# A change to a kernel

A Trainium2 kernel in raw Bass. Each change is traced through the code before it is run; then its result is given, and at the end why.

## The inputs

From the reference program:

~~~python
kernel_name = 'mk_flamingo_gated_d2_seqx_r4_b286a4'
~~~

The reference program's inputs, by name, type and shape:

~~~text
x: float32 [4, 1024, 256]
ctx_1024: float32 [4, 77, 256]
mask_BxS_ff1: float32 [4, 1024]
mask_BxS2_ik0: int32 [4, 77]
g_xattn: float32 [2]
g_ffn: float32 [2]
L0_xattn_Ws: float32 [256, 256]
L0_xattn_W: float32 [256, 256]
L0_xattn_w: float32 [256, 1]
L0_xattn_b: float32 [1, 256]
L0_xattn_Wcw: float32 [1, 256]
L0_xattn_bcw: float32 [1]
L0_xattn_Wcb: float32 [1, 256]
L0_xattn_bcb: float32 [1]
L0_ffn_W: float32 [256, 256]
L0_ffn_b: float32 [256]
L0_ffn_lora_down: float32 [4, 100]
L0_ffn_lora_up: float32 [50, 4]
L0_ffn_down_aux: float32 [100, 256]
L0_ffn_up_aux: float32 [256, 50]
L1_xattn_Wq: float32 [256, 256]
L1_xattn_bq: float32 [256]
L1_xattn_Wk: float32 [256, 256]
L1_xattn_bk: float32 [256]
L1_xattn_Wv: float32 [256, 256]
L1_xattn_bv: float32 [256]
L1_xattn_Wo: float32 [256, 256]
L1_xattn_bo: float32 [256]
L1_ffn_router_w: float32 [16, 256]
L1_ffn_bias: float32 [16]
L1_ffn_gate_w: float32 [16, 256, 256]
L1_ffn_up_w: float32 [16, 256, 256]
L1_ffn_down_w: float32 [16, 256, 256]
L1_ffn_sh_gate_w: float32 [256, 512]
L1_ffn_sh_up_w: float32 [256, 512]
L1_ffn_sh_down_w: float32 [512, 256]
~~~

## The kernel

This version passes the check below. Parts that the changes do not touch are left out, as marked.

~~~python
from contextlib import ExitStack
from dataclasses import dataclass
import numpy as np
import concourse.bass as bass
from concourse import mybir
F32 = mybir.dt.float32
F16 = mybir.dt.float16
I32 = mybir.dt.int32
ALU = mybir.AluOpType
ACT = mybir.ActivationFunctionType
AX = mybir.AxisListType.X
P = 128
D = 256
KC = D // P
B, S, TXT = 4, 1024, 77
TOK = 512
NT = TOK // P
STEPS = B * S // TOK
HALVES = S // TOK
# ... lines 20 to 23 left out
PCH = -(-PAIRS // P)
ROWS = [min(P, PAIRS - P * k) for k in range(PCH)]
GRP = -(-TXT // 4)
SL = 4 * GRP
E, NG, EPG, TOPG, TOPK = 16, 4, 4, 2, 4
EX = E + 2
# ... lines 30 to 32 left out
HRING = 8
SETS = 2 * GRP
SLOTS = 3 * EX
SOFT, FILM, KV, KVN, X1, LN2, LN2T, LIN, LN3, LN3T, QPROJ, PEAK, PEAKT, SCORES, PV, OT, WO, LN4, LN4T, ROUTE = (
    1, 4, 6, 5, 8, 9, 12, 14, 15, 18, 20, 22, 30, (31, 36), (35, 41), 42, 44, 45, 48, 50)
PEAK_SLOTS = [PEAK + u for u in range(NT * KC)]
SCORE_SLOTS = [first + k // 2 for first in SCORES for k in range(PCH)]
# ... lines 40 to 46 stand in the diff
BUSY1 = (2, 5, LN2T, PEAK, PEAK + 2, PEAK + 4, PEAK + 6, SCORES[0], SCORES[0] + 1, SCORES[0] + 2, SCORES[1] + 1)
TANH_SLOTS, TANH_SLOTS1 = ([i for i in range(1, SLOTS - 2) if i not in busy][:SETS] for busy in (BUSY, BUSY1))
KV0 = 20
class Tile:
    def __init__(self, t):
        self.t, self.half = t, t % HALVES
    def at(self, per, k):
        return self.t * per + k
    def batch_at(self, per, k):
        return self.t // HALVES * per + k
    def batch(self):
        return self.t // HALVES
GROUPS = STEPS // 2
CHUNKS = 2 * NT
BLOCKS = 48
NPAIR = BLOCKS // 2
ROWS_G = BLOCKS * P
WORDS = NPAIR
PLACE = 4
# ... lines 66 to 74 stand in the diff
    at: int
    routed: bool
    tile: int = 0
    e: int = 0
    f: int = 0
    g: int = 0
    pair: int = 0
    r: int = 0
    entries: tuple = ()
    y_ps: tuple = ()
# ... lines 85 to 115 stand in the diff
        entries += len(v.entries)
        v.y_before = y_used
        if v.routed or v.f:
# ... lines 119 to 130 left out
UNITS = plan()
START = {v.at: v for v in UNITS}
OF_R = {v.r: v for v in UNITS if v.routed}
OF_S = {(v.tile, v.e, v.f): v for v in UNITS if not v.routed}
ENTRIES = [(v, b) for v in UNITS for b in range(len(v.entries))]
# ... lines 136 to 139 left out
def entry_free(n):
    v, b = ENTRIES[n]
    return v.y_ps[b] if v.routed else v.y_ps[1]
# ... lines 143 to 155 left out
        self.eng, self.sem, self.n = eng, sem, 0
    def link(self, ins):
        ins.then_inc(self.sem, 1)
        self.n += 1
        self.eng.wait_ge(self.sem, self.n)
def build(nc, a, out):
    ctx = ExitStack()
    with ctx:
        ctx.enter_context(nc.allow_non_contiguous_dma(reason="small vectors and matrices, once"))
        def sb(name, shape, dt=F32):
            return ctx.enter_context(nc.sbuf_tensor(name, shape, dt))
        def sem(name):
            return ctx.enter_context(nc.semaphore(name))
        gate_hi, gate_lo, up_hi, up_lo = (sb(n, [P, EX, KC, D], F16) for n in
                                          ("gate_hi", "gate_lo", "up_hi", "up_lo"))
        down_dram = nc.dram_tensor("down_split", [EX, P, 2 * KC * D], F16, kind="Internal").ap()
# ... lines 172 to 178 stand in the diff
        RWh, RWl = sb("RWh", [P, KC, E], F16), sb("RWl", [P, KC, E], F16)
        ident = sb("ident", [P, P])
        head_mask = sb("head_mask", [P, HC, TXT], F16)
        pair_mask = sb("pair_mask", [P, PCH, HC, DH], F16)
        head_sel = sb("head_sel", [P, KC, HC, TXT], F16)
# ... lines 184 to 190 stand in the diff
        text_mask = sb("text_mask", [P, B, SL])
        ctxT_hi, ctxT_lo = sb("ctxT_hi", [P, KC, B * TXT], F16), sb("ctxT_lo", [P, KC, B * TXT], F16)
        gains = sb("gains", [P, 4])
        bcol = sb("bcol", [P, KC])
        bq, bk = sb("bq", [P, KC]), sb("bk", [P, KC])
        wc_cols = sb("wc_cols", [P, 2, KC])
        bc_row = sb("bc_row", [P, 2])
# ... lines 198 to 205 stand in the diff
        stats, norm = sb("stats", [P, NT, 6]), sb("norm", [P, 2, NT])
        veps, dif, nwt = sb("veps", [P, NT]), sb("dif", [P, NT]), sb("nwt", [P, NT])
        K_hi, K_lo = sb("K_hi", [P, KC, PAIRS], F16), sb("K_lo", [P, KC, PAIRS], F16)
        V_hi = sb("V_hi", [P, PCH, KC, P + HC], F16)
        V_lo = sb("V_lo", [P, PCH, KC, P], F16)
        qT_hi, qT_lo = sb("qT_hi", [P, KC, TOK], F16), sb("qT_lo", [P, KC, TOK], F16)
# ... lines 212 to 215 left out
        film = sb("film", [P, 2, NT])
# ... lines 217 to 223 stand in the diff
        before = sb("before", [P, P], F16)
        ones = sb("ones", [P, P], F16)
        iota = sb("iota", [P, BLOCKS])
# ... lines 227 to 234 stand in the diff
        Ws = x_flat[:, 0:512].rearrange("p (k d) -> p k d", k=KC)
        ctx_rows = x_flat[:, 512:1536].rearrange("p (b d) -> p b d", b=B)
        ctxT = work[:, 0:KC * B * TXT].rearrange("p (k t) -> p k t", k=KC)
# ... lines 238 to 254 left out
        half = PCH * TOK // 2
# ... lines 256 to 266 left out
        pick_w = xn_flat[:, TOPK * P:2 * TOPK * P].rearrange("p (k c e) -> p k c e", k=TOPK, c=CHUNKS)
        p0 = 2 * PAIRS
        over = work[:, p0:p0 + E * 8].rearrange("p (e j) -> p e j", e=E)
        lows = work[:, p0 + 128:p0 + 384].rearrange("p (e f) -> p e f", e=E)
        dest = work[:, p0 + 384:p0 + 512].rearrange("p (c e) -> p c e", c=CHUNKS)
# ... lines 272 to 282 stand in the diff
        down_tmp = [(hid_hi, hid_lo, n) for n in range(4)]
        psF = ctx.enter_context(nc.psum_tensor("psF", [P, 3, 512], F32))
# ... lines 285 to 290 left out
        xscan_loaded = sem("xscan_loaded")
        part_stored = [sem("part_stored0"), sem("part_stored1")]
        xc_loaded = [sem("xc_loaded0"), sem("xc_loaded1")]
        xc_stored = [sem("xc_stored0"), sem("xc_stored1")]
        gathered, added, final_stored = sem("gathered"), sem("added"), sem("final_stored")
        last_gathered = [sem(f"last_gathered{n}") for n in range(CHUNKS)]
        last_added = sem("last_added")
        xs_hi, xs_done = sem("xs_hi"), sem("xs_done")
# ... lines 299 to 304 stand in the diff
        text_loaded, wc_loaded, lora_loaded, rows_loaded = (
            sem(n) for n in ("text_loaded", "wc_loaded", "lora_loaded", "rows_loaded"))
# ... lines 307 to 310 left out
        setup_pe, setup_dve, setup_act, setup_chain, pool_chain = (
            sem(n) for n in ("setup_pe", "setup_dve", "setup_act", "setup_chain", "pool_chain"))
        ctx8_ready, kv_ps, kv_hi, kv_lo, kv_chain = (
            sem(n) for n in ("ctx8_ready", "kv_ps", "kv_hi", "kv_lo", "kv_chain"))
        xn_scan, xT_scan, hi_scan, lo_scan = (sem(n) for n in ("xn_scan", "xT_scan", "hi_scan", "lo_scan"))
        feat_ready = sem("feat_ready")
# ... lines 317 to 322 left out
        h_ready = sem("h_ready")
        rho_part = sem("rho_part")
# ... lines 325 to 334 left out
        wo_ps = sem("wo_ps")
# ... lines 336 to 341 left out
        y_ps, y_used = sem("y_ps"), sem("y_used")
        down_loaded = [sem(f"down_loaded{n}") for n in range(4)]
        xv = a["x"].rearrange("b (h t p) d -> (b h) p t d", h=HALVES, p=P)
# ... lines 345 to 355 left out
        def run(prelude, slot):
# ... lines 357 to 362 left out
            for i in range(FINAL):
                slot(i, LAST + 1, None, None)
        def place_due(i, s):
# ... lines 366 to 374 stand in the diff
            return (st, i - KV) if st.half == 0 and st.t else (None, 0)
        def kv_parts(n):
# ... lines 377 to 379 left out
            m, rows = n - 4, ROWS[n - 4]
# ... lines 381 to 384 left out
        def _(sp):
            def load_x(st):
                if st.t >= 2:
                    sp.wait_ge(part_stored[st.half], st.batch_at(16, 0))
# ... lines 389 to 398 stand in the diff
            sp.dma_start(wcol[:, :], a["L0_xattn_w"].rearrange("(k p) o -> p (k o)", p=P)).then_inc(text_loaded, 16)
            sp.dma_start(bcol[:, :], a["L0_xattn_b"].rearrange("o (k p) -> p (k o)", p=P)).then_inc(text_loaded, 16)
            smalls = ["L0_xattn_W", "L0_ffn_W", "L1_xattn_Wk", "L1_xattn_Wv", "L1_xattn_Wq", "L1_xattn_Wo"]
            for n, name in enumerate(smalls):
                dst = small_stage[n].rearrange("p (k d) -> p k d", k=KC)
                sp.dma_start(dst, w256(a[name])).then_inc(small_loaded[n], 16)
# ... lines 405 to 414 left out
            for n, name in enumerate(("g_xattn", "g_ffn")):
                sp.dma_start(gains[:, 2 * n:2 * n + 2], a[name].partition_broadcast(P)).then_inc(rows_loaded, 16)
            for dst, name in ((bq, "L1_xattn_bq"), (bk, "L1_xattn_bk")):
                sp.dma_start(dst[:, :], a[name].rearrange("(k p) -> p k", p=P)).then_inc(rows_loaded, 16)
            for dst, name in ((b1_row, "L0_ffn_b"), (bo_row, "L1_xattn_bo"), (bv_row, "L1_xattn_bv"), (rbias, "L1_ffn_bias")):
                sp.dma_start(dst[:, :], a[name].partition_broadcast(P)).then_inc(rows_loaded, 16)
# ... lines 421 to 424 left out
            for n in range(len(staged) + RING):
                if n >= RING:
                    sp.wait_ge(split_done, n - RING + 1)
                    e, what = staged[n - RING]
                    if what == "down":
                        src = down_tmp[e % 4]
                        sp.dma_start(down_dram[e, :, 0:TOK], src[0][:, e % 4, :]).then_inc(down_stored[e % 4], 16)
                        sp.dma_start(down_dram[e, :, TOK:2 * TOK], src[1][:, e % 4, :]).then_inc(down_stored[e % 4], 16)
                if n < len(staged):
                    e, what = staged[n]
                    sp.dma_start(stage[n % RING].rearrange("p (k d) -> p k d", k=KC), expert(e, what)).then_inc(stage_loaded[n % RING], 16)
# ... lines 436 to 439 left out
            for rows in xs_dram:
                sp.dma_start(rows.rearrange("(n p) c -> p n c", p=P // 2),
                             zeros.to_broadcast([P // 2, ROWS_G // (P // 2), 2 * D])).then_inc(zero_filled, 16)
            def slot(i, s, sc, st):
                T = s * SLOTS + i
                v = began(T, -6)
                if v and v.routed:
                    if v.pair == 0:
                        sp.wait_ge(scattered, 16 * CHUNKS * TOPK * (v.g + 1))
                    if v.r >= XGRING:
                        sp.wait_ge(up_ps, OF_R[v.r - XGRING].n + 1)
                    sp.dma_start_transpose(xg[:, v.r % XGRING], xs_dram[v.g % 2][v.pair * 2 * P:(v.pair + 1) * 2 * P, :]).then_inc(
                        xg_loaded[v.r % XGRING], 16)
                v = began(T, 3)
                if v and v.entries:
# ... lines 455 to 458 left out
                    for b, n in enumerate(v.entries):
                        if n >= 4:
                            sp.wait_ge(y_ps, entry_free(n - 4))
                        dst = down[:, n % 4].rearrange("p a b c -> p (a b c)")
                        if v.routed:
                            e = sp.snap((word >> (4 * b)) & 15, min_val=0, max_val=E - 1)
                            src = down_dram[bass.ds(e, 1)].rearrange("o p n -> (o p) n")
# ... lines 466 to 477 stand in the diff
                    sp.wait_ge(y_used, OF_S[done.t, EX - 1, 1].y_used[1])
# ... lines 479 to 492 stand in the diff
                    sp.dma_start(ov[2 * g + c // NT][:, c % NT], xc[:, n % 2]).then_inc(xc_stored[n % 2], 16)
            run(None, slot)
            for c in range(CHUNKS):
                sp.wait_ge(last_added, c + 1)
                sp.dma_start(ov[2 * GROUPS - 2 + c // NT][:, c % NT], x[:, c // NT, c % NT]).then_inc(final_stored, 16)
            for n in range(2):
                sp.wait_ge(xc_stored[n], 16 * ((GROUPS - 1) * CHUNKS // 2))
            sp.wait_ge(final_stored, 16 * CHUNKS)
        @block.gpsimd
        def _(pool):
# ... lines 503 to 515 left out
            pool.affine_select(out=head_mask[:, :, :], in_=head_mask[:, :, :], compare_op=ALU.is_ge, fill=0.0,
                               base=DH - 1, pattern=[[DH, HC], [0, TXT]], channel_multiplier=-1).then_inc(consts, 1)
# ... lines 518 to 520 left out
            pool.affine_select(out=pair_mask[:, :, :, :], in_=pair_mask[:, :, :, :], compare_op=ALU.is_ge, fill=0.0,
                               base=TXT - 1, pattern=[[-P, PCH], [TXT, HC], [0, DH]], channel_multiplier=-1).then_inc(consts, 1)
# ... lines 523 to 537 left out
            def slot(i, s, sc, st):
                T = s * SLOTS + i
# ... lines 540 to 546 left out
                if v:
                    n = v.n % 4
                    pool.wait_ge(ghi_done, v.n + 1)
                    if v.n >= 4:
                        pool.wait_ge(y_ps, hid_free(UNITS[v.n - 4]))
                    pool.tensor_tensor(hid_lo[:, n], tile[:, n], hid_hi[:, n], ALU.subtract).then_inc(glo_done, 1)
                if st and i == XS:
                    mine = xs[:, st.half]
                    pool.wait_ge(xn_ready, st.at(3, 3))
                    if st.t >= 2:
                        pool.wait_ge(scattered, 16 * CHUNKS * TOPK * (st.t // 2))
                    pool.tensor_copy(mine[:, :, 0:D], xn[:, :, :]).then_inc(xs_hi, 1)
# ... lines 559 to 565 stand in the diff
                        if g < 2:
                            pool.wait_ge(zero_filled, 32)
# ... lines 568 to 576 stand in the diff
                    g, c, n = due
# ... lines 578 to 590 stand in the diff
                        pool.wait_ge(kv_hi, kst.batch_at(9, n + 1))
                        lo, hi, src = kv_parts(n)
                        pool.tensor_tensor(lo, src, hi, ALU.subtract).then_inc(kv_lo, 1)
                if st is None:
                    return
                for m in range(2 * PCH):
                    if i == SCORE_SLOTS[m]:
                        k, rows = m % PCH, ROWS[m % PCH]
                        pool.wait_ge(p_hi_ready, st.at(2 * PCH, m + 1))
                        pool.tensor_tensor(p_lo[0:rows, k], p32[0:rows, m % 2], p_hi[0:rows, k], ALU.subtract).then_inc(p_lo_ready, 1)
            run(None, slot)
            g = GROUPS - 1
            for m, count in enumerate(group_stored(g)):
                pool.wait_ge(y_stored[m], count)
# ... lines 605 to 611 stand in the diff
                for n, (lh, ll, rh, rl) in enumerate(terms):
# ... lines 613 to 616 left out
            def turn(out_, in_, rows=P):
                return pe.transpose(out_, in_, ident[0:rows, 0:rows])
# ... lines 619 to 624 left out
            def setup(part):
# ... lines 626 to 639 left out
                if part == 2:
                    pe.wait_ge(lora_loaded, 80)
                    pe.wait_ge(feat_ready, 2)
# ... lines 643 to 660 left out
            owners = {}
# ... lines 662 to 677 left out
            def gate(v):
# ... lines 679 to 689 left out
                    pe.wait_ge(lo_ready, Tile(v.tile).at(8, 8))
# ... lines 691 to 697 stand in the diff
                    if v.y_before:
# ... lines 699 to 717 stand in the diff
                width = CHUNKS * E
                pe.matmul(psF[:, 1, 0:width], before[:, :], chosen, start=True, stop=False)
                for c in range(1, CHUNKS):
                    pe.matmul(psF[:, 1, c * E:width], ones[:, :], chosen[:, 0:width - c * E], start=False, stop=c == CHUNKS - 1)
# ... lines 722 to 731 stand in the diff
                pe.wait_ge(h_ready, st.at(2 * TXT, 8 * g + (c + 1) * len(js)))
# ... lines 733 to 736 left out
                last.then_inc(rho_part, 1)
            def prelude(j, st):
                if j == NORM1T:
                    pe.wait_ge(xn_scan, st.at(1, 1))
                    if st.t == 1:
# ... lines 742 to 748 stand in the diff
                    if st.t == 0:
# ... lines 750 to 766 left out
            def slot(i, s, sc, st):
                T = s * SLOTS + i
# ... lines 769 to 789 left out
                if kst and 0 <= k0 < KVN:
# ... lines 791 to 799 left out
                    for n in range(2 * k0, min(2 * (k0 + 1), 9)):
# ... lines 801 to 807 left out
                        else:
                            m = n - 4
                            rows = ROWS[m]
# ... lines 811 to 866 left out
                for m in range(2 * PCH):
                    if i == SCORE_SLOTS[m]:
                        c, k, rows = m // PCH, m % PCH, ROWS[m % PCH]
# ... lines 870 to 875 left out
                        dst = psF[0:rows, k % 2]
# ... lines 877 to 882 left out
                if i in PV:
                    c = PV.index(i)
                    pe.wait_ge(p_lo_ready, st.at(2 * PCH, PCH * (c + 1)))
                    for t in range(NT):
                        cut, col = slice(t * P, (t + 1) * P), t % 2 * (P + HC)
                        for k in range(PCH):
                            rows = ROWS[k]
# ... lines 890 to 899 left out
                if i == WO:
                    pe.wait_ge(lo_ready, st.at(8, 6))
                    for t in range(NT):
# ... lines 903 to 905 left out
                        if t % 2:
                            last.then_inc(wo_ps, 1)
# ... lines 908 to 919 left out
        def _(act):
            def high_half(dst, ready, per, n, st, done, last=0):
                if on_dve(last, st):
                    return
                for c in range(KC):
                    act.wait_ge(ready, st.at(per, 2 * n + c + 1))
                    act.copy(dst[:, c], psF[:, c]).then_inc(done, 1)
            def prelude(j, st):
                if j == NORM1T:
                    high_half(xT_hi, xT_scan, 2, 0, st, hi_scan, last=2)
            def scan(i, st):
# ... lines 931 to 950 stand in the diff
                    scan(i, sc)
                v = began(T, 3)
                if v:
                    n = v.n % 4
                    act.wait_ge(g_done, v.n + 1)
                    if v.n >= 4:
                        act.wait_ge(y_ps, hid_free(UNITS[v.n - 4]))
# ... lines 958 to 961 left out
                if v:
# ... lines 963 to 972 left out
                    act.activation(tile[:, n], psG[:, v.n % 2], ACT.Tanh, scale=0.5).then_inc(tanh_done, 1)
# ... lines 974 to 996 left out
                for m in range(2 * PCH):
                    if i == SCORE_SLOTS[m]:
                        k, rows = m % PCH, ROWS[m % PCH]
# ... lines 1000 to 1015 left out
        def _(dve):
# ... lines 1017 to 1019 left out
            sn = Chain(dve, scan_chain)
            kv = Chain(dve, kv_chain)
            pl = Chain(dve, place_chain)
# ... lines 1023 to 1078 left out
            def split_expert(n):
                e, what = staged[n]
                dve.wait_ge(stage_loaded[n % RING], 16 * (n // RING + 1))
                if what == "down":
                    if e >= 4:
                        dve.wait_ge(down_stored[e % 4], 32 * (e // 4))
                    hi, lo, src = hid_hi[:, e % 4], hid_lo[:, e % 4], stage[n % RING]
                else:
                    hi, lo = (gate_hi, gate_lo) if what == "gate" else (up_hi, up_lo)
                    hi, lo, src = hi[:, e], lo[:, e], stage[n % RING].rearrange("p (k d) -> p k d", k=KC)
                split(su, hi, lo, src).then_inc(split_done, 1)
# ... lines 1090 to 1102 left out
            def inverse_root(ch, rstd):
                ch.link(dve.tensor_scalar(rstd.bitcast(I32), veps[:, :].bitcast(I32), -0.5, 1597463007.0,
                                          ALU.mult, ALU.add))
                for _ in range(3):
                    ch.link(dve.tensor_tensor(nwt[:, :], rstd, rstd, ALU.mult))
                    ch.link(dve.scalar_tensor_tensor(out=nwt[:, :], in0=nwt[:, :], scalar=-0.5, in1=veps[:, :],
# ... lines 1109 to 1118 stand in the diff
                for c in range(KC):
# ... lines 1120 to 1123 left out
                    dve.tensor_tensor(lo[:, c], psF[:, c], hi[:, c], ALU.subtract).then_inc(done, 1)
# ... lines 1125 to 1170 left out
            def choose(st):
# ... lines 1172 to 1174 left out
                dve.tensor_scalar(sel[:, mine], grank[:, mine], float(TOPK), None, ALU.is_lt).then_inc(sel_ready, 1)
# ... lines 1176 to 1183 left out
            def place(g):
# ... lines 1185 to 1187 left out
                dve.wait_ge(xs_done, 2 * g + 2)
# ... lines 1189 to 1198 left out
                pl.link(dve.tensor_tensor(fill, iota[0:1, :].unsqueeze(2).to_broadcast([1, BLOCKS, E]),
                                          past[0:1].unsqueeze(1).to_broadcast([1, BLOCKS, E]), ALU.is_ge))
                pl.link(dve.tensor_reduce(owner, fill, AX, ALU.add))
# ... lines 1202 to 1211 stand in the diff
                dve.wait_ge(pos_read, g + 1)
                for k in range(TOPK):
                    dve.scalar_tensor_tensor(out=pick[:, k], in0=grank[:, :, :], scalar=float(k), in1=dest,
                                             op0=ALU.is_equal, op1=ALU.mult)
                    last = dve.scalar_tensor_tensor(out=pick_w[:, k], in0=grank[:, :, :], scalar=float(k), in1=gw[:, :, :],
# ... lines 1217 to 1224 stand in the diff
                    dve.wait_ge(y_used, OF_S[v.tile, E, 1].y_used[b])
                for t in (2 * b, 2 * b + 1):
# ... lines 1227 to 1230 left out
            def keep_rows(v):
                dve.wait_ge(y_ps, v.y_ps[1])
# ... lines 1233 to 1239 stand in the diff
                return last
            def prelude(j, st):
                if j == NORM1:
# ... lines 1243 to 1251 stand in the diff
                    low_half(xT_hi, xT_lo, hi_scan, 2, 0, st, lo_scan, turned=xT_scan, last=2)
# ... lines 1253 to 1263 stand in the diff
                        setup((0, 3, 6, 10).index(i) + 2)
                    for n in range(len(staged) * i // (SLOTS - 3), min(len(staged) * (i + 1) // (SLOTS - 3), len(staged))):
                        split_expert(n)
            def slot(i, s, sc, st):
                T = s * SLOTS + i
# ... lines 1269 to 1285 left out
                if st and i == 0:
                    dve.wait_ge(rho_part, st.at(SETS, SETS))
# ... lines 1288 to 1291 left out
                    choose(ex)
# ... lines 1293 to 1304 stand in the diff
                    prelude(phase, nx)
                kst, k0 = kv_stage(i, sc, st)
# ... lines 1307 to 1313 left out
                if kst and 0 <= k0 < KVN:
                    for n in range(2 * k0, min(2 * (k0 + 1), 9)):
# ... lines 1316 to 1324 left out
                        else:
                            m, rows = n - 4, ROWS[n - 4]
# ... lines 1327 to 1403 left out
                for m in range(2 * PCH):
                    if i == SCORE_SLOTS[m]:
                        k, rows = m % PCH, ROWS[m % PCH]
# ... lines 1407 to 1455 left out
~~~

## The check

Each version is built for the chip and then run in the instruction-level simulator with its race detector on. The run must end, and the outputs must be finite and agree with the reference within bounds. A version can fail by a data race, a semaphore race, a deadlock, NaN or inf, wrong values, a read of memory that it has not written, or a refusal by the build. The simulator fills memory that was never written with NaN and refuses most reads of bytes that still belong to an earlier tile.

## Change 1, to the kernel above

~~~diff
--- before.py
+++ after.py
@@ -40,7 +40,7 @@
 ROUTE_SLOTS = [ROUTE, ROUTE + 2, ROUTE + 3]
 CHOOSE = 3
 NORM1, NORM1T, FEAT, COPY = 0, 3, 5, 6
-PRELUDE = [48, 49, 51, 53, 53]
+PRELUDE = [27, 29, 51, 52, 53]
 PRELUDE0 = [42, 43, 45, 47, 53]
 PHASES = [NORM1, NORM1 + 1, NORM1T, FEAT, COPY]
 BUSY = (LN2T, LN3T, QPROJ, SCORES[0], SCORES[0] + 1, SCORES[0] + 2, SCORES[1], SCORES[1] + 1, OT, LN4T, PRELUDE[2])
@@ -66,9 +66,11 @@
 XS = 47
 SCATTER = 5
 XGRING = 3
-COMB = 5
+COMB = 6
+COMB_STEPS = (7, 8, 10)
+RESIDENT = 9
 LAST = STEPS + 2
-FINAL = 8
+FINAL = 15
 @dataclass
 class Unit:
     n: int
@@ -85,31 +87,41 @@
     y_used: tuple = ()
     y_before: int = 0
     stored: int = 0
+    resident: bool = False
 def plan():
     units = []
     nxt = [0] * GROUPS
-    def routed(s, u, g):
-        p = nxt[g]
-        nxt[g] += 1
-        units.append(Unit(len(units), s * SLOTS + 3 * u, True, g=g, pair=p, r=g * NPAIR + p))
-    for s in range(2, LAST + 1):
-        for u in range(6, 10):
-            if s - 2 < STEPS:
-                j = u - 6
-                units.append(Unit(len(units), s * SLOTS + 3 * u, False, tile=s - 2, e=E + j // 2, f=j % 2))
-        for u in range(18 if s == LAST else 16):
-            if 6 <= u < 10 and s < LAST:
-                continue
-            behind, now = (s - 5) // 2, (s - 3) // 2
-            g = now if s % 2 == 0 or u >= 10 else behind
-            if 0 <= g < GROUPS and nxt[g] < NPAIR and s >= 2 * g + 3:
-                routed(s, u, g)
+    def routed(s, us, g):
+        for u in us:
+            units.append(Unit(len(units), s * SLOTS + 3 * u, True, g=g, pair=nxt[g], r=g * NPAIR + nxt[g], resident=s >= RESIDENT))
+            nxt[g] += 1
+    def shared(s, u, t):
+        for j in range(4):
+            units.append(Unit(len(units), s * SLOTS + 3 * (u + j), False, tile=t, e=E + j // 2, f=j % 2, resident=s >= RESIDENT))
+    for s in range(2, STEPS):
+        shared(s, 6, s - 2)
+    shared(8, 10, 6)
+    shared(9, 0, 7)
+    routed(3, range(10, 16), 0)
+    routed(4, [*range(6), *range(10, 16)], 0)
+    routed(5, range(6), 0)
+    routed(5, range(10, 16), 1)
+    routed(6, [*range(6), *range(10, 16)], 1)
+    routed(7, range(6), 1)
+    routed(7, range(10, 14), 2)
+    routed(8, range(10), 2)
+    routed(9, range(4, 14), 2)
+    routed(9, range(14, 18), 3)
+    routed(10, range(18), 3)
+    routed(11, range(2), 3)
     units.sort(key=lambda v: v.at)
     entries = y_ps = y_used = 0
     stored = [0] * 4
     for n, v in enumerate(units):
         v.n = n
-        if v.routed:
+        if v.resident:
+            pass
+        elif v.routed:
             v.entries = (entries, entries + 1)
         elif v.f:
             v.entries = (entries,)
@@ -172,7 +184,9 @@
         xs_dram = [nc.dram_tensor(f"xs_rows{n}", [ROWS_G, 2 * D], F16, kind="Internal").ap() for n in range(2)]
         y_dram = [nc.dram_tensor(f"y_rows{n}", [ROWS_G, D], F32, kind="Internal").ap() for n in range(GROUPS)]
         x_part = nc.dram_tensor("x_part", [STEPS, P, NT * D], F32, kind="Internal").ap()
-        down = sb("down", [P, 4, 2, KC, D], F16)
+        big = sb("big", [P, E * D * KC])
+        big16 = big[:, :].bitcast(F16).rearrange("p (e a k d) -> p e a k d", e=E, a=2, k=KC)
+        down = big16[:, 0:4]
         W0h, W0l, W1h, W1l, Wqh, Wql, Wkh, Wkl, Wvh, Wvl, Woh, Wol = (
             sb(n, [P, KC, D], F16) for n in ("W0h", "W0l", "W1h", "W1l", "Wqh", "Wql",
                                              "Wkh", "Wkl", "Wvh", "Wvl", "Woh", "Wol"))
@@ -184,7 +198,6 @@
         lower = sb("lower", [P, E, E], F16)
         text_bias = sb("text_bias", [P, KC, B * TXT])
         scan_norm = sb("scan_norm", [P, 2, 2, NT])
-        text_now = sb("text_now", [P, KC, TXT])
         wcol = sb("wcol", [P, KC])
         wslide = sb("wslide", [P, KC, 63])
         coef_w, coef_b = sb("coef_w", [P, B, SL]), sb("coef_b", [P, B, SL])
@@ -198,8 +211,6 @@
         b1_row, bo_row, bv_row = sb("b1_row", [P, D]), sb("bo_row", [P, D]), sb("bv_row", [P, D])
         rbias = sb("rbias", [P, E])
         x = sb("x", [P, 2, NT, D])
-        xscan = sb("xscan", [P, NT, D])
-        feat = sb("feat", [P, KC, TOK])
         xn = sb("xn", [P, NT, D])
         xT_hi, xT_lo = sb("xT_hi", [P, KC, TOK], F16), sb("xT_lo", [P, KC, TOK], F16)
         eT_hi, eT_lo = sb("eT_hi", [P, KC, TOK], F16), sb("eT_lo", [P, KC, TOK], F16)
@@ -217,7 +228,9 @@
         sh_scale = sb("sh_scale", [P, 1])
         tile = sb("tile", [P, 4, TOK])
         hid_hi, hid_lo = sb("hid_hi", [P, 4, TOK], F16), sb("hid_lo", [P, 4, TOK], F16)
-        tanh_tiles = sb("tanh_tiles", [P, HRING, TOK])
+        tanh_tiles = big[:, 4 * TOK:12 * TOK].rearrange("p (n t) -> p n t", n=HRING)
+        feat = big[:, 12 * TOK:14 * TOK].rearrange("p (k t) -> p k t", k=KC)
+        xscan = big[:, 14 * TOK:16 * TOK].rearrange("p (t d) -> p t d", t=NT)
         xs = sb("xs", [P, 2, NT, 2 * D], F16)
         xg = sb("xg", [P, XGRING, 2 * KC, 2 * P], F16)
         xc = sb("xc", [P, 2, D])
@@ -227,8 +240,8 @@
         grank = sb("grank", [P, CHUNKS, E])
         gw = sb("gw", [P, CHUNKS, E])
         sel = sb("sel", [P, CHUNKS, E], F16)
-        slot_i = sb("slot_i", [P, 2, CHUNKS, TOPK], I32)
-        wk = sb("wk", [P, 2, CHUNKS, TOPK])
+        slot_i = sb("slot_i", [P, GROUPS, CHUNKS, TOPK], I32)
+        wk = sb("wk", [P, GROUPS, CHUNKS, TOPK])
         ids = sb("ids", [1, 2, WORDS], I32)
         work = sb("work", [P, 7 * TOK])
         x_flat = x[:, :, :, :].rearrange("p h t d -> p (h t d)")
@@ -272,11 +285,13 @@
         share, nblk, first, past = (work[:, p0 + 512 + E * n:p0 + 512 + E * (n + 1)] for n in range(4))
         slot_f = work[:, p0 + 576:p0 + 608].rearrange("p (c k) -> p c k", c=CHUNKS)
         owner = work[0:1, p0 + 608:p0 + 608 + BLOCKS]
-        last_rows = [tanh_tiles[:, 2 * n:2 * n + 2].rearrange("p a (k d) -> p (a k) d", k=2) for n in range(4)]
-        last_rows += [xn[:, :, :], xscan[:, :, :], feat[:, :, :].rearrange("p c (k d) -> p (c k) d", k=2),
-                      work[:, 0:NT * D].rearrange("p (k d) -> p k d", k=NT)]
+        last_rows = [big[:, 1024 * n:1024 * (n + 1)].rearrange("p (k d) -> p k d", k=TOPK) for n in range(CHUNKS)]
+        feat_rows = feat.rearrange("p c (k d) -> p (c k) d", k=2)
+        rows = [work[:, 1024 * n:1024 * (n + 1)].rearrange("p (k d) -> p k d", k=TOPK) for n in range(3)]
+        comb_rows = [[xscan], [xscan, feat_rows], [xn[:, :, :], *rows]]
+        down_last = [t[:, :, :].rearrange("p k (n d) -> p (k n) d", n=2).rearrange("p (a f) d -> p a f d", a=2) for t in (qT_hi, qT_lo)]
         stage = [tile[:, n, :] for n in range(4)]
-        stage += [down[:, n].rearrange("p a b c -> p (a b c)").bitcast(F32) for n in range(4)]
+        stage += [big[:, n * TOK:(n + 1) * TOK] for n in range(4)]
         small_stage = [xs[:, h, 2 * n:2 * n + 2].rearrange("p t d -> p (t d)").bitcast(F32) for h in range(2) for n in range(2)]
         small_stage += [t[:, :, :].rearrange("p k t -> p (k t)").bitcast(F32) for t in (eT_hi, eT_lo)]
         RING = len(stage)
@@ -299,6 +314,7 @@
         sel_ready, pos_ps, pos_read = sem("sel_ready"), sem("pos_ps"), sem("pos_read")
         slots_ready, ids_ready, scattered = sem("slots_ready"), sem("ids_ready"), sem("scattered")
         zero_filled = sem("zero_filled")
+        resident_loaded, last_loaded = sem("resident_loaded"), sem("last_loaded")
         xg_loaded = [sem(f"xg_loaded{n}") for n in range(XGRING)]
         y_stored = [sem(f"y_stored{n}") for n in range(4)]
         place_chain, add_chain = sem("place_chain"), sem("add_chain")
@@ -366,9 +382,14 @@
             g = (s - 3) // 2
             return g if i == PLACE and s % 2 and 0 <= g < GROUPS else None
         def chunk_due(i, s, lag):
-            g, c = (s - 6) // 2, (i - lag) // COMB
-            due = s % 2 == 0 and 0 <= g < GROUPS - 1 and i >= lag and (i - lag) % COMB == 0 and c < CHUNKS
-            return (g, c, g * CHUNKS + c) if due else None
+            T = s * SLOTS + i - lag
+            for g, first_step in enumerate(COMB_STEPS):
+                c, odd = divmod(T - first_step * SLOTS, COMB)
+                if not odd and 0 <= c < CHUNKS:
+                    return g, c, g * CHUNKS + c
+            return None
+        def rows_of(g, c):
+            return comb_rows[g][c % len(comb_rows[g])]
         def kv_stage(i, sc, st):
             if st is None:
                 return (sc, i - KV0) if sc and sc.t == 0 else (None, 0)
@@ -389,10 +410,8 @@
                 sp.dma_start(x[:, st.half], xv[st.t]).then_inc(x_loaded[st.half], 16)
             def load_scan(st):
                 if st.t:
-                    sp.wait_ge(xn_scan, st.at(1, 0))
-                if st.t == STEPS - 1:
-                    sp.wait_ge(added, CHUNKS)
-                sp.dma_start(xscan[:, :, :], xv[st.t]).then_inc(xscan_loaded, 16)
+                    sp.wait_ge(xT_scan, st.at(2, 0))
+                sp.dma_start(xscan, xv[st.t]).then_inc(xscan_loaded, 16)
             load_scan(Tile(0))
             sp.dma_start(ctx_rows[0:TXT], a["ctx_1024"].rearrange("b t d -> t b d")).then_inc(text_loaded, 16)
             sp.dma_start(Ws, w256(a["L0_xattn_Ws"])).then_inc(text_loaded, 16)
@@ -466,12 +485,28 @@
                         else:
                             src = down_dram[v.e]
                         sp.dma_start(dst, src).then_inc(down_loaded[n % 4], 16)
+                if s == RESIDENT - 1 and i == 2:
+                    sp.wait_ge(rho_part, STEPS * SETS)
+                    sp.dma_start(big16[:, 4:12].rearrange("p e a k d -> p e (a k d)"),
+                                 down_dram[4:12].rearrange("e p n -> p e n")).then_inc(resident_loaded, 16)
+                if s == RESIDENT - 1 and i == SLOTS - 3:
+                    sp.wait_ge(y_ps, entry_free(len(ENTRIES) - 1))
+                    sp.dma_start(big16[:, 0:4].rearrange("p e a k d -> p e (a k d)"),
+                                 down_dram[0:4].rearrange("e p n -> p e n")).then_inc(resident_loaded, 16)
+                if s == RESIDENT - 1 and i == SLOTS - 2:
+                    sp.wait_ge(wo_ps, 2 * STEPS)
+                    for n in range(2):
+                        sp.dma_start(down_last[n], down_dram[E + n].rearrange("p (a f d) -> p a f d", a=2, f=2)).then_inc(last_loaded, 16)
+                if s == RESIDENT and i == 0:
+                    sp.wait_ge(added, 2 * CHUNKS)
+                    sp.dma_start(big16[:, 12:16].rearrange("p e a k d -> p e (a k d)"),
+                                 down_dram[12:16].rearrange("e p n -> p e n")).then_inc(resident_loaded, 16)
                 v = began(T, 10)
                 if v and v.routed:
                     sp.wait_ge(y_used, v.y_used[0])
                     rows = y_dram[v.g][v.pair * 2 * P:(v.pair + 1) * 2 * P, :].rearrange("(b p) d -> p b d", p=P)
                     sp.dma_start(rows, tile[:, v.n % 4].rearrange("p (b d) -> p b d", b=2)).then_inc(y_stored[v.n % 4], 16)
-                if sc and 1 <= sc.t < STEPS - 1 and i == (44 if sc.t == STEPS - 2 else 3):
+                if sc and 1 <= sc.t < STEPS - 1 and i == 3:
                     load_scan(Tile(s + 1))
                 if 2 <= s < STEPS and i == 38:
                     done = Tile(s - 2)
@@ -479,14 +514,14 @@
                     sp.dma_start(x_part[done.t], x[:, done.half].rearrange("p t d -> p (t d)")).then_inc(part_stored[done.half], 16)
                 if 2 <= s < STEPS and i == 43:
                     load_x(Tile(s))
-                due = chunk_due(i, s, 0)
+                due = chunk_due(i, s, 2)
                 if due:
                     g, c, n = due
                     if n >= 2:
                         sp.wait_ge(xc_stored[n % 2], 16 * (n // 2))
                     t = 2 * g + c // NT
                     sp.dma_start(xc[:, n % 2], x_part[t, :, c % NT * D:(c % NT + 1) * D]).then_inc(xc_loaded[n % 2], 16)
-                due = chunk_due(i, s, COMB - 1)
+                due = chunk_due(i, s, COMB)
                 if due:
                     g, c, n = due
                     sp.wait_ge(added, n + 1)
@@ -559,7 +594,8 @@
                     pool.wait_ge(xs_hi, st.at(1, 1))
                     pool.tensor_tensor(mine[:, :, D:2 * D], xn[:, :, :], mine[:, :, 0:D], ALU.subtract).then_inc(xs_done, 1)
                 g = (s - 3) // 2
-                if s % 2 and 0 <= g < GROUPS and SCATTER <= i < SCATTER + 16:
+                width = 16 if g < GROUPS - 1 else 24
+                if s % 2 and 0 <= g < GROUPS and SCATTER <= i < SCATTER + width:
                     if i == SCATTER:
                         pool.wait_ge(xs_done, 2 * g + 2)
                         pool.wait_ge(slots_ready, g + 1)
@@ -568,9 +604,9 @@
                         else:
                             for v in [OF_R[(g - 1) * NPAIR - 1 - m] for m in range(XGRING)]:
                                 pool.wait_ge(xg_loaded[v.r % XGRING], 16 * (v.r // XGRING + 1))
-                    for n in range(2 * (i - SCATTER), 2 * (i - SCATTER) + 2):
+                    for n in range(32 * (i - SCATTER) // width, 32 * (i - SCATTER + 1) // width):
                         c, k = n // TOPK, n % TOPK
-                        pool.indirect_dma_start(xs_dram[g % 2], bass.IndirectOffsetOnAxis(ap=slot_i[:, g % 2, c, k:k + 1], axis=0),
+                        pool.indirect_dma_start(xs_dram[g % 2], bass.IndirectOffsetOnAxis(ap=slot_i[:, g, c, k:k + 1], axis=0),
                                                 xs[:, c // NT, c % NT], None).then_inc(scattered, 16)
                 due = chunk_due(i, s, 0)
                 if due:
@@ -578,13 +614,11 @@
                     if c == 0:
                         for m, count in enumerate(group_stored(g)):
                             pool.wait_ge(y_stored[m], count)
-                        if s < STEPS:
-                            pool.wait_ge(xn_scan, s + 1)
-                    if n:
-                        pool.wait_ge(added, n)
+                    if c >= len(comb_rows[g]):
+                        pool.wait_ge(added, n + 1 - len(comb_rows[g]))
                     for k in range(TOPK):
-                        pool.indirect_dma_start(xscan[:, k], None, y_dram[g],
-                                                bass.IndirectOffsetOnAxis(ap=slot_i[:, g % 2, c, k:k + 1], axis=0)).then_inc(gathered, 16)
+                        pool.indirect_dma_start(rows_of(g, c)[:, k], None, y_dram[g],
+                                                bass.IndirectOffsetOnAxis(ap=slot_i[:, g, c, k:k + 1], axis=0)).then_inc(gathered, 16)
                 kst, k0 = kv_stage(i, sc, st)
                 if kst and 0 <= k0 < KVN:
                     for n in range(2 * k0, min(2 * (k0 + 1), 9)):
@@ -605,7 +639,7 @@
             for c in range(CHUNKS):
                 for k in range(TOPK):
                     pool.indirect_dma_start(last_rows[c][:, k], None, y_dram[g],
-                                            bass.IndirectOffsetOnAxis(ap=slot_i[:, g % 2, c, k:k + 1], axis=0)).then_inc(last_gathered[c], 16)
+                                            bass.IndirectOffsetOnAxis(ap=slot_i[:, g, c, k:k + 1], axis=0)).then_inc(last_gathered[c], 16)
         @block.tensor
         def _(pe):
             def product(out_, terms):
@@ -691,7 +725,6 @@
                 gate_up(v, psG, gate_hi, gate_lo).then_inc(gate_ps, 1)
             def up(v):
                 gate_up(v, psU, up_hi, up_lo).then_inc(up_ps, 1)
-                owners.pop(v.n, None)
             def down_part(v, b):
                 if b == 0:
                     pe.wait_ge(glo_done, v.n + 1)
@@ -699,19 +732,26 @@
                         pe.wait_ge(y_used, v.y_before)
                 elif not v.routed:
                     pe.wait_ge(y_used, v.y_used[0])
+                if v.routed and v.resident:
+                    pe.wait_ge(resident_loaded, 48)
+                    e = owners[v.n][b]
+                    wd = [[big16[:, bass.ds(e, 1), a, f].rearrange("p o d -> p (o d)") for f in range(2)] for a in range(2)]
+                elif v.resident:
+                    pe.wait_ge(last_loaded, 32)
+                    wd = [[down_last[v.e - E][:, a, f] for f in range(2)] for a in range(2)]
+                else:
+                    n = v.entries[b if v.routed else 0]
+                    pe.wait_ge(down_loaded[n % 4], 16 * (n // 4 + 1))
+                    wd = [[down[:, n % 4, a, f] for f in range(2)] for a in range(2)]
                 if v.routed:
-                    n = v.entries[b]
-                    pe.wait_ge(down_loaded[n % 4], 16 * (n // 4 + 1))
                     cut = [slice((2 * b + f) * P, (2 * b + f + 1) * P) for f in range(2)]
                     last = product(psY[:, b], [(hid_hi[:, v.n % 4, cut[f]], hid_lo[:, v.n % 4, cut[f]],
-                                                down[:, n % 4, 0, f], down[:, n % 4, 1, f]) for f in range(2)])
+                                                wd[0][f], wd[1][f]) for f in range(2)])
                 else:
-                    n = v.entries[0]
-                    pe.wait_ge(down_loaded[n % 4], 16 * (n // 4 + 1))
                     for t in (2 * b, 2 * b + 1):
                         cut = slice(t * P, (t + 1) * P)
                         last = product(psY[:, t % 2], [(hid_hi[:, (v.n - 1 + f) % 4, cut], hid_lo[:, (v.n - 1 + f) % 4, cut],
-                                                        down[:, n % 4, 0, f], down[:, n % 4, 1, f]) for f in range(2)])
+                                                        wd[0][f], wd[1][f]) for f in range(2)])
                 last.then_inc(y_ps, 1)
             def positions():
                 chosen = sel[:, :, :].rearrange("p c e -> p (c e)")
@@ -722,10 +762,10 @@
                 for c in range(CHUNKS):
                     last = pe.matmul(psF[:, 1, width:width + E], ones[:, :], sel[:, c], start=c == 0, stop=c == CHUNKS - 1)
                 return last
-            def transpose_x(done):
+            def transpose_x(done, src=xn):
                 for c in range(KC):
                     for t in range(NT):
-                        last = turn(psF[:, c, t * P:(t + 1) * P], xn[:, t, c * P:(c + 1) * P])
+                        last = turn(psF[:, c, t * P:(t + 1) * P], src[:, t, c * P:(c + 1) * P])
                     last.then_inc(done, 1)
             def rho_set(st, g, c):
                 js = range(min(4, TXT - 4 * g))
@@ -742,7 +782,7 @@
                         pe.wait_ge(kv_hi, 9)
                     if st.t >= 2:
                         pe.wait_ge(score_ready, st.at(1, -1))
-                    transpose_x(xT_scan)
+                    transpose_x(xT_scan, xscan)
                     if st.t == 0:
                         setup(0)
                 if j == FEAT:
@@ -931,20 +971,20 @@
                 for s in range(SETS):
                     if i == tanh_slots(st)[s]:
                         g, c = s // 2, s % 2
-                        if s == 0:
-                            act.wait_ge(feat_ready, st.at(2, 2))
-                            if st.t:
-                                act.wait_ge(rho_part, st.at(SETS, 0))
-                            if st.t == 0:
-                                act.wait_ge(rows_loaded, 128)
-                                act.activation(gains[:, :], gains[:, :], ACT.Tanh).then_inc(setup_act, 1)
+                        if s < 2:
+                            act.wait_ge(feat_ready, st.at(2, s + 1))
+                        if s == 0 and st.t:
+                            act.wait_ge(rho_part, st.at(SETS, 0))
+                        if s == 6 and st.t == 0:
+                            act.wait_ge(rows_loaded, 128)
+                            act.activation(gains[:, :], gains[:, :], ACT.Tanh).then_inc(setup_act, 1)
                         js = range(min(4, TXT - 4 * g))
                         if s >= 2:
                             act.wait_ge(rho_part, st.at(SETS, s - 1))
                         for j in js:
                             n = 8 * g + c * len(js) + j
                             act.activation(tanh_tiles[:, n % HRING], feat[:, c], ACT.Tanh,
-                                           bias=text_now[:, c, 4 * g + j:4 * g + j + 1]).then_inc(h_ready, 1)
+                                           bias=text_bias[:, c, st.batch() * TXT + 4 * g + j:st.batch() * TXT + 4 * g + j + 1]).then_inc(h_ready, 1)
             def slot(i, s, sc, st):
                 T = s * SLOTS + i
                 if sc:
@@ -1109,10 +1149,10 @@
                                                      op0=ALU.mult, op1=ALU.mult))
                     ch.link(dve.scalar_tensor_tensor(out=rstd, in0=nwt[:, :], scalar=1.5, in1=rstd,
                                                      op0=ALU.add, op1=ALU.mult))
-            def normalise(ch, src, norm, done):
+            def normalise(ch, src, norm, done, dst=xn):
                 inverse_root(ch, norm[:, 1])
                 for t in range(NT):
-                    last = dve.tensor_scalar(xn[:, t, :], src[:, t, :], norm[:, 0, t:t + 1], norm[:, 1, t:t + 1],
+                    last = dve.tensor_scalar(dst[:, t, :], src[:, t, :], norm[:, 0, t:t + 1], norm[:, 1, t:t + 1],
                                              ALU.subtract, ALU.mult)
                 last.then_inc(done, 1)
             def low_half(hi, lo, ready, per, n, st, done, turned=xT_ps, last=0):
@@ -1202,10 +1242,8 @@
                 pl.link(dve.tensor_scalar(owner, owner, float(E - 1), None, ALU.min))
                 if g >= 2:
                     dve.wait_ge(up_ps, OF_R[(g - 1) * NPAIR - 1].n + 1)
-                    for v in [OF_R[(g - 1) * NPAIR - 1]]:
-                        for m in v.entries:
-                            dve.wait_ge(down_loaded[m % 4], 16 * (m // 4 + 1))
-                    dve.wait_ge(gathered, 16 * TOPK * CHUNKS * (g - 1))
+                    for m in OF_R[(g - 1) * NPAIR - 1].entries:
+                        dve.wait_ge(down_loaded[m % 4], 16 * (m // 4 + 1))
                 two = owner.rearrange("p (w b) -> p w b", b=2)
                 dve.scalar_tensor_tensor(out=ids[0:1, n], in0=two[:, :, 1], scalar=float(E), in1=two[:, :, 0],
                                          op0=ALU.mult, op1=ALU.add).then_inc(ids_ready, 1)
@@ -1217,8 +1255,8 @@
                                                     op0=ALU.is_equal, op1=ALU.mult)
                 pl.link(last)
                 pl.link(dve.tensor_reduce(slot_f.rearrange("p c k -> p k c"), pick, AX, ALU.add))
-                dve.tensor_copy(slot_i[:, n], slot_f).then_inc(slots_ready, 1)
-                pl.link(dve.tensor_reduce(wk[:, n].rearrange("p c k -> p k c"), pick_w, AX, ALU.add))
+                dve.tensor_copy(slot_i[:, g], slot_f).then_inc(slots_ready, 1)
+                pl.link(dve.tensor_reduce(wk[:, g].rearrange("p c k -> p k c"), pick_w, AX, ALU.add))
             def add_shared(v, b):
                 dve.wait_ge(y_ps, v.y_ps[b])
                 if v.e > E:
@@ -1233,7 +1271,7 @@
                 dve.tensor_copy(tile[:, v.n % 4].rearrange("p (b d) -> p b d", b=2), psY[:, :, :]).then_inc(y_used, 1)
             def add_rows(dst, rows, g, c):
                 for k in range(TOPK):
-                    last = dve.scalar_tensor_tensor(out=dst, in0=rows[:, k], scalar=wk[:, g % 2, c, k:k + 1], in1=dst,
+                    last = dve.scalar_tensor_tensor(out=dst, in0=rows[:, k], scalar=wk[:, g, c, k:k + 1], in1=dst,
                                                     op0=ALU.mult, op1=ALU.add)
                     if k < TOPK - 1:
                         ad.link(last)
@@ -1243,9 +1281,7 @@
                     dve.wait_ge(xscan_loaded, st.at(16, 16))
                     moments(sn, xscan, scan_norm[:, st.half])
                 if j == NORM1 + 1:
-                    if st.t >= 2:
-                        dve.wait_ge(xs_done, st.t - 1)
-                    normalise(sn, xscan, scan_norm[:, st.half], xn_scan)
+                    normalise(sn, xscan, scan_norm[:, st.half], xn_scan, dst=xscan)
                     if st.t == 0:
                         setup(0)
                 if j == NORM1T:
@@ -1253,11 +1289,11 @@
                     if st.t == 0:
                         setup(1)
                 if j == COPY:
-                    if st.t:
-                        dve.wait_ge(h_ready, st.at(2 * TXT, 0))
                     dve.wait_ge(feat_ps, st.at(1, 1))
-                    dve.tensor_copy(feat[:, :, :], psF[:, 0:KC]).then_inc(feat_ready, 1)
-                    dve.tensor_copy(text_now[:, :, :], text_bias[:, :, bass.ds(st.batch() * TXT, TXT)]).then_inc(feat_ready, 1)
+                    for c in range(KC):
+                        if st.t:
+                            dve.wait_ge(h_ready, st.at(2 * TXT, c - 1))
+                        dve.tensor_copy(feat[:, c], psF[:, c]).then_inc(feat_ready, 1)
             def scan(i, st):
                 if st.t == 0:
                     if i in (0, 3, 6, 10):
@@ -1293,12 +1329,12 @@
                 g = place_due(i, s)
                 if g is not None:
                     place(g)
-                due = chunk_due(i, s, COMB - 2)
+                due = chunk_due(i, s, COMB - 1)
                 if due:
                     g, c, n = due
                     dve.wait_ge(gathered, 16 * TOPK * (n + 1))
                     dve.wait_ge(xc_loaded[n % 2], 16 * (n // 2 + 1))
-                    add_rows(xc[:, n % 2], xscan, g, c).then_inc(added, 1)
+                    add_rows(xc[:, n % 2], rows_of(g, c), g, c).then_inc(added, 1)
                 if sc:
                     scan(i, sc)
                 for phase, nx in preludes(i, sc):
~~~

### Trace

1. Hunks in order.
- Constants: `PRELUDE` is now 27, 29, 51, 52, 53; `COMB = 6`, `COMB_STEPS = (7, 8, 10)`, `RESIDENT = 9`, `FINAL = 15`.
- `plan()` lists its units by hand; units of step 9 onwards are `resident` and take no `entries`.
- `big` replaces `down`, `tanh_tiles`, `feat` and `xscan`. `text_now` goes. `slot_i` and `wk` get `GROUPS` sets.
- `last_rows` is redefined over `big`; `comb_rows` and `down_last` are new views. `resident_loaded` and `last_loaded` are new semaphores.
- `chunk_due` changes. `load_scan` waits on `xT_scan`. SP gets the resident loads.
- Pool: scatter width, gather target and gather waits. PE: `owners.pop` removed, `down_part` rewritten, `transpose_x` reads `xscan`.
- ACT reads `text_bias` and waits per half of `feat`. DVE normalises `xscan` in place and copies `feat` per half; `add_rows` takes `rows_of`.

2. Plan. SLOTS = 3*18 = 54, STEPS = 8, NPAIR = 24.
- Group 0 has 6+12+6 = 24 units, group 1 has 6+12+6, group 2 has 4+10+10, group 3 has 4+18+2.
- Shared tiles 0 to 5 run in steps 2 to 7 at u 6..9, tile 6 in step 8 at u 10..13, tile 7 in step 9 at u 0..3.
- No slot is taken twice. The last unit starts at step 11 slot 3, and its store is at slot 13, under `FINAL = 15`. The plan holds.

3. Space and layout.
- `big` is 8192 words, 32 KiB. Removed are 8+16+4+4 KiB and 616 bytes; `slot_i` and `wk` add 256 bytes each. The total falls.
- In units of 512 words: `down` is 0..3, `tanh_tiles` 4..11, `feat` 12..13, `xscan` 14..15. One expert is 1024 fp16, exactly one unit. The views do not overlap.

4. Does the SP load of `xscan` wait for its last reader? `sp.wait_ge(xT_scan, st.at(2, 0))` for tile 1 asks for 2, for tile 7 asks for 14. Each transpose gives two increments, so every earlier tile has been read. DVE's in-place normalise follows its own moments through the chain. This closes on that wait.

5. Is `feat` overwritten early by the copy? DVE waits h_ready >= 154t-1 before half 0 and 154t before half 1. The last group has one j, so n = 152 reads half 0 and n = 153 reads half 1; a count of 153 covers all half 0 reads. ACT waits 2t+1, then 2t+2. Both directions close.

6. Resident loads.
- Experts 4..11 land on the tanh tiles after `rho_part` reaches 8*40, all of PE's reads. Experts 0..3 wait for the last entry's y_ps.
- Experts 12..15 land on `feat` and `xscan` after `added` reaches 16, the chunks of groups 0 and 1. `down_last` over qT waits `wo_ps` 16. PE waits 48 and 32, both full totals.
- `owners` is read after its pop was removed. How the registers behind it are held lies in lines 679 to 689, left out, so nothing is concluded there.

7. First gather into `xscan`. `chunk_due(i, s, 0)` at s = 7, i = 0 has T = 378 = 7*54, so g = 0, c = 0. Pool issues four indirect DMAs into `rows_of(0, 0)`, which is `xscan`. Who read `xscan` last?
- SP loads tile 7 at step 6 slot 3 through `load_scan(Tile(s + 1))`. DVE normalises it at slot 29. PE reads it at slot 51 of step 6 in `transpose_x(xT_scan, xscan)`.
- The old guard, `if s < STEPS: pool.wait_ge(xn_scan, s + 1)`, is gone. Before c = 0 the printed waits are only `y_stored[m]` for group 0. `if c >= len(comb_rows[g])` is 0 >= 1, so no `added` wait either.
- Group 0 ends with the unit at step 5 slot 15, stored at slot 25 of step 5. That says nothing of step 6 slot 51.

8. Does an earlier wait on Pool order it anyway?
- At `XS` = 47 of step 6, Pool waits xn_ready of tile 5, made by DVE around slot 45. That covers the normalise at 29, not the transpose at 51.
- The last unit before step 7 starts at slot 45 (u = 15). ACT's block at `began(T, 3)`, which waits g_done and then guards the hid buffers, is at slot 48, before ACT's own `xT_scan` wait at slot 51. Pool's ghi_done wait for that unit therefore does not carry it.
- The unit at step 7 slot 0 has its ACT block at slot 3, after the gather. The kv stage starts at slot 6. The p_hi_ready waits end by the early forties.
- Lines 540 to 546 on Pool are left out and are not guessed at.
On the printed lines the SWDGE writes to words 7168..8191 of `big` and PE's reads of the same words are unordered. The architecture page of the Trainium skill says engines run in parallel and meet only through semaphores. If the gather arrives first, tile 7's scan features are gathered rows as well.

9. Second gather target. At step 8 slot 6, g = 1, c = 1 writes `feat_rows`. Pool has probably taken ghi_done of the unit at step 8 slot 0, which ACT makes at slot 3, after its step 7 tanh calls. ACT's queue is strict FIFO, so that order is plausible, though Pool's exact lag is not printed.

10. The semaphore `gathered`. In group 1 the chunks c = 0 (n = 8) and c = 1 (n = 9) are both issued without an `added` wait. DVE waits `16 * TOPK * (n + 1)` = 576 for n = 8. Can chunk 9's increments fill that count? Chunk 9 is issued at slot 6, and DVE's wait for chunk 8 is at slot 5, with nothing holding Pool behind it. The DMA page of the Trainium skill warns that two DMAs in flight on one semaphore can do exactly this. Group 2, with four row sets, has the same weakness in step 10. It comes later than step 7.

11. Remaining places.
- `ids[0:1, n]` for group 3 waits up_ps and the down loads of group 1's last unit, which is in step 7 and has entries.
- `xc` loads at lag 2 wait on `xc_stored` by parity.
- The final gather over `big` waits for group 3's y_stored, so every resident read is done.

12. Weighing. Step 7 slot 0 comes first: the gather into `xscan` has lost its guard against PE's new, later read of `xscan`, and no printed wait replaces it. The shared `gathered` count is the second fault, met in step 8. Only an unseen Pool wait would spare the first. The forecast is a data race on `xscan`, with a semaphore race as the next candidate.

Verdict before the run: it fails with a data race (chance of passing: 17 in 100).

### Result

The version failed with a semaphore race.

~~~text
SemaphoreRace: Pool (I-3011) increments semaphore 110:gathered from 576 to 592 and is not ordered after DVE (I-33845)'s wait for it >= 576, which can be met by Pool (I-2993) (incremented it to 528), Pool (I-2996) (incremented it to 544), Pool (I-2999) (incremented it to 560), Pool (I-3002) (incremented it to 576) and also by Pool (I-2996) (incremented it to 544), Pool (I-2999) (incremented it to 560), Pool (I-3002) (incremented it to 576) and this update: on hardware the wait may pass after either.
~~~

## Trying a fix

Trace step 10: DVE's wait for 576 belongs to chunk n = 8, and Pool's update to 592 to chunk 9. Pool must see chunk 8 landed first, without waiting for its add. Steps 7 and 9 leave the order of the reads of `xscan` and `feat` unsettled; both get waits.

~~~diff
--- before.py
+++ after.py
@@ -615,4 +615,10 @@
                         for m, count in enumerate(group_stored(g)):
                             pool.wait_ge(y_stored[m], count)
+                        if g == 0:
+                            pool.wait_ge(xT_scan, 2 * STEPS)
+                        if g == 1:
+                            pool.wait_ge(h_ready, STEPS * 2 * TXT)
+                    if n:
+                        pool.wait_ge(gathered, 16 * TOPK * n)
                     if c >= len(comb_rows[g]):
                         pool.wait_ge(added, n + 1 - len(comb_rows[g]))
~~~

Each chunk's increments now follow every increment that the previous DVE wait counted, so 592 cannot help meet 576. Several row sets may still hold rows awaiting their adds. The two guards ask for final totals, 16 and 1232, produced before steps 7 and 8, so a deadlock is unlikely. No semaphore or space is added. The remaining risk is a hidden race in the resident loads or behind left-out lines. Chance of passing: 77 in 100.

The patched version passed the check.

The run confirms that making Pool wait for the previous chunk to land removes the reported race; nothing ran on a chip. With one shared semaphore this is one of the two orders that make the count safe. It gives up overlap between consecutive chunks' gathers, which a semaphore for each row set could keep within a group. The `xT_scan` and `h_ready` guards guess that no left-out line orders those reads; no run tested them alone. Chunk 8 still reuses `xscan` without a printed `added` wait for chunk 7.

## Why change 1 failed

An increment that a wait did not count is safe when it is ordered after that wait or after the increments that the wait counted. The replaced guard `if n: pool.wait_ge(added, n)` gave the first order by letting one chunk be in flight. The new guard lets Pool issue chunk 9 while chunk 8 is still landing, which gives neither order. A chip could be harmed: the DMA page of the Trainium skill reports stale reads, seen in one test program, when two DMAs in flight share one semaphore.

The trace in hindsight. Step 12 ranked step 10's fault second to the gather into `xscan` of steps 7 and 8. That ranking was the error. Step 10 rests on printed lines for its figures. Its words "nothing holding Pool behind it" also assume that no left-out Pool line waits for DVE between slots 5 and 6, and the message bears that out. Step 8 rested on the absence of a printed Pool wait while saying that lines 540 to 546 were not guessed at. Step 12 nevertheless put first the finding with the wider gap, because step 7 comes earlier in the program.

The failing run's message names no `xscan` race. The patched version adds a guard there, so its pass does not settle whether one was needed.

Step 10 also left out the join between groups. Chunk 8 has c = 0 and so no `added` wait, though it reuses `xscan` and `gathered` after chunk 7. In the patched version Pool waits for chunk 7's rows to land, which orders the count. It does not by itself order the new rows after DVE's reads of the old ones; what does is not printed.

To carry over. When a ring of gather buffers is deepened, check that the next chunk's increments of a cumulative DMA semaphore are ordered after the wait for the current chunk, or after the increments that this wait counts. When two suspected faults both rest on a missing wait, rank first the one that leaves less to lines that are not printed.
